# A change to a kernel

A Trainium2 kernel in Tile for eight cores. Each change is traced through the code before it is run; then its result is given, and at the end why.

## The inputs

From the reference program:

~~~python
kernel_name = 'mk_adj_resnorm_d1_adj_r2_2c1de7'
_drawn_inputs = setup_float32
def setup_float32(seed: int=0):
    np.random.seed(seed)
    _w = jnp.asarray
    def _rec_inputs():
        import jax
        import jax.numpy as jnp
        _gk = jax.random.key(0)
        x = -0.000929 + 1 * jax.random.normal(jax.random.fold_in(_gk, 1), (8192, 128), jnp.float32)
        _a = jax.random.bernoulli(jax.random.fold_in(_gk, 2), 0.000244141, (8192, 8192))
        _a = jnp.logical_or(_a, jnp.eye(8192, dtype=bool))
        _af = _a.astype(jnp.float32)
        _af = _af * jax.random.uniform(jax.random.fold_in(_gk, 3), (8192, 8192), jnp.float32, 0.05, 1)
        adj = _af
        return (x, adj)
    x, adj = _rec_inputs()
    def _L0_gnn_setup():
        import jax, jax.numpy as jnp
        import numpy as np
        N = 4096
        F_IN = 128
        F_OUT = 128
        key = jax.random.key(0)
        k1, k2, k3, k4 = jax.random.split(key, 4)
        x = jax.random.normal(k1, (N, F_IN), dtype=jnp.float32)
        adjacency = jax.random.uniform(k2, (N, N), dtype=jnp.float32)
        W = jax.random.normal(k3, (F_OUT, F_IN), dtype=jnp.float32) * (1.0 / np.sqrt(F_IN))
        b = jax.random.normal(k4, (F_OUT,), dtype=jnp.float32) * 0.01
        return {'x': x, 'adjacency': adjacency, 'W': W, 'b': b}
    _L0_gnn_all = _L0_gnn_setup()
    _L0_gnn_in = {k: v for k, v in _L0_gnn_all.items() if k in ('W', 'b')}
    del _L0_gnn_all
    return {'x': x, 'adj': adj, 'L0_gnn_W': _L0_gnn_in['W'], 'L0_gnn_b': _L0_gnn_in['b']}
def setup_float32(seed=0):
    import zlib
    import numpy as np
    out = dict(_drawn_inputs(seed))
    spreads = {}
    factors = {'L0_gnn_b': 6.437}
    for name, (base, spread) in spreads.items():
        noise = np.random.default_rng([zlib.crc32(name.encode()), seed]).standard_normal(out[name].shape)
        drawn = base * np.exp(spread * noise) if base else spread * noise
        out[name] = jnp.asarray(drawn.astype(out[name].dtype))
    for name, factor in factors.items():
        out[name] = (out[name] * factor).astype(out[name].dtype)
    return out
def setup_inputs():
    return {k: jnp.asarray(v).astype(jnp.bfloat16) for k, v in setup_float32(0).items()}
~~~

## The kernel

This version passes the check below.

~~~python
import concourse.bass as bass
from concourse import mybir
from concourse.masks import make_identity
F32 = mybir.dt.float32
BF = mybir.dt.bfloat16
ALU = mybir.AluOpType
ACTF = mybir.ActivationFunctionType
ET = mybir.EngineType
AX = mybir.AxisListType.X
def input_shard_spec():
    return {"adj": (("core_a", "core_b", "hbm"), None)}
def kernel(tc, ins, outs):
    nc = tc.nc
    adj, x, w, b = ins["adj"], ins["x"], ins["L0_gnn_W"], ins["L0_gnn_b"]
    out = outs[0]
    GROUPS = [list(range(8))]
    NT = 8
    DVE_ROWS = {1: (), 2: (1,), 3: (1,), 4: (1,), 5: (1,), 6: (1,), 7: (1, 3)}
    with tc.sbuf_pool(name="const", bufs=1) as const, tc.sbuf_pool(
        name="big", bufs=1
    ) as big, tc.tile_pool(name="ps", bufs=1, space=bass.MemoryType.PSUM) as ps, tc.manual_schedule(
        engines={ET.PE, ET.DVE, ET.Activation, ET.Pool}
    ):
        xn = big.tile([128, 32, 2, 128], BF, name="xn", tag="at7")
        wn = const.tile([128, 128], BF, name="wn")
        nc.scalar.dma_start(out=wn[:], in_=w[:, :])
        bt = const.tile([128, 128], BF, name="bt")
        nc.scalar.dma_start(out=bt[:], in_=b[None, :].to_broadcast([128, 128]))
        pid = nc.scalar.partition_id()
        xo = const.tile([128, 8, 128], BF, name="xo")
        nc.scalar.dma_start(
            out=xo[:].rearrange("p (u b) f -> p u b f", u=4),
            in_=x[bass.ds(pid * 1024, 1024), :].rearrange("(u p b) f -> p u b f", u=4, b=2),
        )
        av = adj[:, :].rearrange("(u h i r b) (g c) -> u b h g r i c", u=4, h=2, i=2, b=2, g=4)
        xv = x[:, :].rearrange("(R v k c b) f -> v R c k (b f)", R=8, v=2, k=16, b=2)
        for v in range(2):
            for R in range(8):
                nc.sync.dma_start(
                    out=xn[R * 16 : (R + 1) * 16, v * 16 : (v + 1) * 16].rearrange("c k b f -> c k (b f)"),
                    in_=xv[v, R],
                )
        nat = {}
        for t in range(NT):
            for h in range(2):
                an = big.tile([128, 2, 2048], BF, name=f"an{t}_{h}", tag="nat", bufs=4)
                for g in range(4):
                    nc.sync.dma_start(out=an[g * 32 : (g + 1) * 32], in_=av[t // 2, t % 2, h, g])
                nat[t, h] = an
        idf = const.tile([128, 128], F32, name="idf")
        make_identity(nc, idf[:])
        idb = const.tile([128, 128], BF, name="idb")
        nc.vector.tensor_copy(idb[:], idf[:])
        sel = const.tile([128, 4, 32], F32, name="sel")
        nc.vector.tensor_copy(sel[:, 0, :], idf[:, 0:32])
        for g in range(1, 4):
            nc.vector.tensor_tensor(
                out=sel[:, 0, :], in0=sel[:, 0, :], in1=idf[:, g * 32 : (g + 1) * 32], op=ALU.add
            )
        for i in range(1, 4):
            nc.vector.tensor_copy(sel[:, i, :], sel[:, 0, :])
        imask = const.tile([128, 4], F32, name="imask")
        nc.vector.tensor_reduce(out=imask[:], in_=idf[:].rearrange("p (i r) -> p i r", r=32), axis=AX, op=ALU.add)
        onec = const.tile([128, 1], BF, name="onec")
        nc.vector.memset(onec[:], 1.0)
        epsc = const.tile([128, 1], F32, name="epsc")
        nc.vector.memset(epsc[:], 1e-5)
        warm = const.tile([128, 1], F32, name="warm")
        nc.scalar.activation(out=warm[:], in_=epsc[:], func=ACTF.Abs_reciprocal_sqrt)
        S = big.tile([128, 32, 2, 128], BF, name="S")
        Sv = S[:].rearrange("p k b f -> p (k b) f")
        xnv = xn[:].rearrange("p k b f -> p (k b) f")
        So = const.tile([128, 8, 128], F32, name="So")
        AT = [big.tile([128, 32, 128], F32, name=f"at{t}", tag=f"at{t}") for t in range(NT)]
        atb = [a[:].bitcast(BF).rearrange("p k (i b) -> p k i b", b=2) for a in AT]
        recv = [const.tile([128, 8], F32, name=f"recv{t}") for t in range(NT)]
        sq = [const.tile([16, 8], F32, name=f"sq{t}") for t in range(NT)]
        part = [const.tile([128, 4], F32, name=f"part{t}") for t in range(NT)]
        deg1 = const.tile([128, 8], F32, name="deg1")
        dinvc = const.tile([128, 8], F32, name="dinvc")
        junkA = const.tile([128, 2048], BF, name="junkA")
        junkD = const.tile([128, 1024], BF, name="junkD")
        wT = const.tile([128, 128], BF, name="wT")
        Y = {}
        def y_bank(h):
            Y[h] = ps.tile([128, 2, 128], F32, name=f"Yt{h}", tag=f"Y{h}", padded_shape=[128, 4, 128])
        def s_stage(blocks, between):
            tps, xts = {}, {}
            N = len(blocks)
            def head(n):
                if n < N:
                    tps[n] = ps.tile([128, 8, 128], BF, name="tp", tag=f"Y{n % 2}")
                    for q in range(8):
                        nc.tensor.transpose(tps[n][:, q, :], blocks[n][0][:, q, :], idb[:])
            def evac(n):
                if n < N:
                    xts[n] = const.tile([128, 8, 128], BF, name="xt", bufs=2)
                    nc.scalar.copy(
                        xts[n][:].rearrange("p a f -> p (a f)").bitcast(F32),
                        tps[n][:].rearrange("p a f -> p (a f)").bitcast(F32),
                    )
            head(0)
            head(1)
            evac(0)
            for n, (_, dst) in enumerate(blocks):
                evac(n + 1)
                for h in range(2):
                    sp = ps.tile([128, 4, 128], F32, name="sp", tag=("Y2", "st0", "Y3", "st1")[2 * (n % 2) + h])
                    for q in range(4):
                        nc.tensor.matmul(
                            sp[:, q, :], lhsT=xts[n][:, h * 4 + q, :], rhs=wT[:],
                            start=q == 0, stop=q == 3, skip_group_check=True,
                        )
                    bias = bt[:].unsqueeze(1).to_broadcast([128, 4, 128])
                    if h:
                        nc.vector.tensor_tensor(out=dst[:, 4:8], in0=sp[:], in1=bias, op=ALU.add)
                    else:
                        st = const.tile([128, 4, 128], F32, name="st", bufs=2)
                        nc.scalar.copy(st[:], sp[:])
                        nc.gpsimd.tensor_tensor(out=dst[:, 0:4], in0=st[:], in1=bias, op=ALU.add)
                head(n + 2)
                if n in between:
                    between[n]()
        first = [True] * 4
        def main(t, s, last=False):
            u, bb = s // 2, s % 2
            for n in range(8):
                nc.tensor.matmul(
                    Y[t // 2][:, t % 2, :], lhsT=atb[t][:, 8 * u + n, :, bb], rhs=S[:, 8 * u + n, bb, :],
                    start=first[t // 2], stop=last and n == 7, skip_group_check=True,
                )
                first[t // 2] = False
        def transposes(t, h, which=3):
            for i in (2 * h, 2 * h + 1):
                if not which & (1 << i % 2):
                    continue
                src = nat[t, h][:].bitcast(F32)[:, i % 2, :]
                nc.vector.transpose(
                    AT[t][:, :, i * 32 : (i + 1) * 32].rearrange("p k (a c) -> p k a c", a=2),
                    src.rearrange("p (a k c) -> p k a c", a=2, c=16),
                )
        def rowsums(t, h):
            if t == 0:
                return
            a = nat[t, h]
            for i in (2 * h, 2 * h + 1):
                acc = part[t][:, i : i + 1]
                if i in DVE_ROWS[t]:
                    nc.vector.scalar_tensor_tensor(
                        out=junkD[:], in0=a[:, i % 2, 0:1024], scalar=1.0, in1=a[:, i % 2, 1024:2048],
                        op0=ALU.mult, op1=ALU.add, accum_out=acc,
                    )
                else:
                    nc.scalar.activation(out=junkA[:], in_=a[:, i % 2, :], func=ACTF.Copy, accum_out=acc)
        def rs_pe(t):
            rc = ps.tile([128, 1], F32, name="rc", tag="sm", bufs=2)
            for k in range(64):
                nc.tensor.matmul(
                    rc[:], lhsT=atb[t][:, k // 2, :, k % 2], rhs=onec[:], start=k == 0, stop=k == 63
                )
            dc = const.tile([128, 1], F32, name="dc")
            nc.scalar.copy(dc[:], rc[:])
            nc.scalar.activation(out=part[t][:], in_=imask[:], func=ACTF.Copy, scale=dc[:])
        def exchange(t):
            rp = ps.tile([16, 4, 2], F32, name="rp", tag="sm", bufs=2)
            for hh in range(2):
                nc.tensor.matmul(
                    rp[:, :, hh], lhsT=sel[:, 0, hh * 16 : hh * 16 + 16], rhs=part[t][:], start=True, stop=True
                )
            nc.scalar.activation(out=sq[t][:], in_=rp[:].rearrange("p a b -> p (a b)"), func=ACTF.Abs_reciprocal_sqrt, bias=1.0)
            cc.remote_dma_broadcast_einops(
                recv[t][:], sq[t][:], remote_sem=cc.sems[t], repeat="R p f -> S (R p) f"
            )
            cc.wait_inc(cc.sems[t], 16, acquire=[recv[t][:]])
        def own_deg(t):
            cp = ps.tile([128, 4], F32, name="cp", tag="sm", bufs=2)
            nc.tensor.matmul(cp[:], lhsT=sel[:].rearrange("p i r -> p (i r)"), rhs=part[t][:], start=True, stop=True)
            junk4 = const.tile([128, 4], F32, name="junk4", bufs=2)
            nc.vector.scalar_tensor_tensor(
                out=junk4[:], in0=cp[:], scalar=1.0, in1=imask[:], op0=ALU.add, op1=ALU.mult,
                accum_out=deg1[:, t : t + 1],
            )
        def own_scale(lo, hi):
            nc.scalar.activation(out=dinvc[:, lo:hi], in_=deg1[:, lo:hi], func=ACTF.Abs_reciprocal_sqrt)
        def own_term(t):
            for _ in range(2):
                nc.gpsimd.tensor_tensor(
                    out=So[:, t, :], in0=So[:, t, :], in1=dinvc[:, t : t + 1].to_broadcast([128, 128]), op=ALU.mult
                )
            nc.gpsimd.tensor_tensor(out=So[:, t, :], in0=So[:, t, :], in1=xo[:, t, :], op=ALU.add)
        def scale(s):
            u, bb = s // 2, s % 2
            if s < NT - 1:
                for k in (0, 4):
                    sl = S[:, 8 * u + k : 8 * u + k + 4, bb, :]
                    nc.gpsimd.tensor_tensor(
                        out=sl, in0=sl, in1=recv[s][:, k : k + 4].unsqueeze(2).to_broadcast([128, 4, 128]),
                        op=ALU.mult,
                    )
            else:
                for k in range(8):
                    sl = S[:, 8 * u + k, bb, :]
                    nc.vector.tensor_scalar(
                        out=sl, in0=sl, scalar1=recv[s][:, k : k + 1], scalar2=None, op0=ALU.mult
                    )
        with tc.collective(replica_groups=GROUPS, shared_outs=[r[:] for r in recv], sems=NT) as cc:
            tp = ps.tile([128, 8, 128], BF, name="tp", tag="Y0")
            nc.tensor.transpose(tp[:, 0, :], wn[:], idb[:])
            nc.vector.tensor_copy(wT[:], tp[:, 0, :])
            blocks = [(xnv[:, n * 8 : n * 8 + 8], Sv[:, n * 8 : n * 8 + 8]) for n in range(8)]
            s_stage(
                blocks + [(xo[:], So[:])],
                {5: lambda: transposes(0, 0, 1), 6: lambda: transposes(0, 0, 2)},
            )
            for h in range(4):
                y_bank(h)
            transposes(0, 1)
            rs_pe(0)
            exchange(0)
            for t in range(NT):
                units = [(i, t - 1) for i in range(t)] + [(t, s) for s in range(t)]
                scale(t)
                if t < NT - 1:
                    rowsums(t + 1, 0)
                    transposes(t + 1, 0)
                own_deg(t)
                if t in (3, 6):
                    own_scale(t - 3 + t // 6, t + 1)
                if t >= 4:
                    own_term(t - 4)
                if t < NT - 1:
                    rowsums(t + 1, 1)
                    transposes(t + 1, 1)
                cut = len(units) - min(3, len(units))
                for un in units[:cut]:
                    main(*un)
                if t < NT - 1:
                    exchange(t + 1)
                for un in units[cut:]:
                    main(*un)
            own_scale(7, 8)
            for t in range(4, 8):
                own_term(t)
        ga = [big.tile([128, 8, 512], BF, name=f"ga{h}", tag="nat", bufs=4) for h in range(2)]
        ov = out[:, :].rearrange("(R u p b) f -> p R u (b f)", R=8, u=4, b=2)
        sums = const.tile([128, 8], F32, name="sums")
        nmean = const.tile([128, 8], F32, name="nmean")
        ssq = const.tile([128, 8], F32, name="ssq")
        rstd = const.tile([128, 8], F32, name="rstd")
        yo = const.tile([128, 8, 128], BF, name="yo")
        junkE = const.tile([128, 128], F32, name="junkE")
        with tc.collective(replica_groups=GROUPS, shared_outs=[g[:] for g in ga], sems=4) as cc2:
            for u in range(4):
                q = slice(2 * u, 2 * u + 2)
                for t in (2 * u, 2 * u + 1):
                    main(t, NT - 1, last=True)
                for t in (2 * u, 2 * u + 1):
                    nc.vector.scalar_tensor_tensor(
                        out=So[:, t, :], in0=Y[u][:, t % 2, :], scalar=dinvc[:, t : t + 1], in1=So[:, t, :],
                        op0=ALU.mult, op1=ALU.add, accum_out=sums[:, t : t + 1],
                    )
                nc.vector.tensor_scalar(
                    out=nmean[:, q], in0=sums[:, q], scalar1=-1.0 / 128, scalar2=None, op0=ALU.mult
                )
                for t in (2 * u, 2 * u + 1):
                    nc.scalar.activation(
                        out=junkE[:], in_=So[:, t, :], func=ACTF.Square, bias=nmean[:, t : t + 1],
                        accum_out=ssq[:, t : t + 1],
                    )
                nc.scalar.activation(
                    out=rstd[:, q], in_=ssq[:, q], func=ACTF.Abs_reciprocal_sqrt, scale=1.0 / 128, bias=epsc[:]
                )
                for t in (2 * u, 2 * u + 1):
                    nc.vector.tensor_scalar(
                        out=yo[:, t, :], in0=So[:, t, :], scalar1=nmean[:, t : t + 1], scalar2=rstd[:, t : t + 1],
                        op0=ALU.add, op1=ALU.mult,
                    )
                dst = ga[u // 2][:].rearrange("p R (v q) -> p R v q", v=2)[:, :, u % 2, :]
                cc2.remote_dma_broadcast_einops(
                    dst, yo[:, q, :].rearrange("p t f -> p (t f)"), remote_sem=cc2.sems[u], repeat="R p f -> S p R f"
                )
                cc2.wait_inc(cc2.sems[u], 16, acquire=[dst])
                nc.sync.dma_start(out=ov[:, :, u, :], in_=dst)
~~~

## The check

Each version is built for the chip and then run in the instruction-level simulator with its race detector on. The run must end, and the outputs must be finite and agree with the reference within bounds. A version can fail by a data race, a semaphore race, a deadlock, NaN or inf, wrong values, a read of memory that it has not written, or a refusal by the build. The simulator fills memory that was never written with NaN and refuses most reads of bytes that still belong to an earlier tile. Tile gives a tile its slot at its first write; tiles of one tag take their slots in the order in which the code first writes them, while other ready work may be reordered; a deadlock over slots is found when the kernel is built. The race detector takes semaphore waits and drains, with what follows from them, as order. Queue order serves between TensorE's matmuls and transposes, except in the row-tile case below; on another engine it does not order a compute instruction's write after an earlier compute instruction's read, whatever the distance. It also counts as data races, when nothing orders them, two engines on one PSUM bank and 32-partition quadrant, reads included; two matmuls from different row tiles of one tiling mode into one bank and quadrant; and two Pool instructions in which different Q7 cores both read or both write the same 16 partitions, the cores being counted from each operand's start partition. A wait on an engine's compute instruction covers its earlier compute instructions. Most reads of SBUF or PSUM bytes last written under another tensor's name are refused, padding included.

## Change 1, to the kernel above

~~~diff
--- before.py
+++ after.py
@@ -15,7 +15,8 @@
     out = outs[0]
     GROUPS = [list(range(8))]
     NT = 8
-    DVE_ROWS = {1: (), 2: (1,), 3: (1,), 4: (1,), 5: (1,), 6: (1,), 7: (1, 3)}
+    NPE = 3
+    DVE_ROWS = {3: (1,), 4: (1,), 5: (1,), 6: (1,), 7: (1, 3)}
     with tc.sbuf_pool(name="const", bufs=1) as const, tc.sbuf_pool(
         name="big", bufs=1
     ) as big, tc.tile_pool(name="ps", bufs=1, space=bass.MemoryType.PSUM) as ps, tc.manual_schedule(
@@ -44,8 +45,9 @@
         for t in range(NT):
             for h in range(2):
                 an = big.tile([128, 2, 2048], BF, name=f"an{t}_{h}", tag="nat", bufs=4)
-                for g in range(4):
-                    nc.sync.dma_start(out=an[g * 32 : (g + 1) * 32], in_=av[t // 2, t % 2, h, g])
+                for i in range(2):
+                    for g in range(4):
+                        nc.sync.dma_start(out=an[g * 32 : (g + 1) * 32, i], in_=av[t // 2, t % 2, h, g][:, i])
                 nat[t, h] = an
         idf = const.tile([128, 128], F32, name="idf")
         make_identity(nc, idf[:])
@@ -140,7 +142,7 @@
                     src.rearrange("p (a k c) -> p k a c", a=2, c=16),
                 )
         def rowsums(t, h):
-            if t == 0:
+            if t < NPE:
                 return
             a = nat[t, h]
             for i in (2 * h, 2 * h + 1):
@@ -158,7 +160,7 @@
                 nc.tensor.matmul(
                     rc[:], lhsT=atb[t][:, k // 2, :, k % 2], rhs=onec[:], start=k == 0, stop=k == 63
                 )
-            dc = const.tile([128, 1], F32, name="dc")
+            dc = const.tile([128, 1], F32, name="dc", bufs=2)
             nc.scalar.copy(dc[:], rc[:])
             nc.scalar.activation(out=part[t][:], in_=imask[:], func=ACTF.Copy, scale=dc[:])
         def exchange(t):
@@ -198,11 +200,15 @@
                         op=ALU.mult,
                     )
             else:
-                for k in range(8):
+                for k in range(5):
                     sl = S[:, 8 * u + k, bb, :]
                     nc.vector.tensor_scalar(
                         out=sl, in0=sl, scalar1=recv[s][:, k : k + 1], scalar2=None, op0=ALU.mult
                     )
+                sl = S[:, 8 * u + 5 : 8 * u + 8, bb, :]
+                nc.gpsimd.tensor_tensor(
+                    out=sl, in0=sl, in1=recv[s][:, 5:8].unsqueeze(2).to_broadcast([128, 3, 128]), op=ALU.mult
+                )
         with tc.collective(replica_groups=GROUPS, shared_outs=[r[:] for r in recv], sems=NT) as cc:
             tp = ps.tile([128, 8, 128], BF, name="tp", tag="Y0")
             nc.tensor.transpose(tp[:, 0, :], wn[:], idb[:])
@@ -223,22 +229,26 @@
                 if t < NT - 1:
                     rowsums(t + 1, 0)
                     transposes(t + 1, 0)
-                own_deg(t)
-                if t in (3, 6):
-                    own_scale(t - 3 + t // 6, t + 1)
-                if t >= 4:
-                    own_term(t - 4)
                 if t < NT - 1:
                     rowsums(t + 1, 1)
                     transposes(t + 1, 1)
+                if t:
+                    own_deg(t - 1)
+                if t == 4:
+                    own_scale(0, 4)
+                if t >= 4:
+                    own_term(t - 4)
                 cut = len(units) - min(3, len(units))
                 for un in units[:cut]:
                     main(*un)
+                if t + 1 < NPE:
+                    rs_pe(t + 1)
                 if t < NT - 1:
                     exchange(t + 1)
                 for un in units[cut:]:
                     main(*un)
-            own_scale(7, 8)
+            own_deg(7)
+            own_scale(4, 8)
             for t in range(4, 8):
                 own_term(t)
         ga = [big.tile([128, 8, 512], BF, name=f"ga{h}", tag="nat", bufs=4) for h in range(2)]
~~~

### Trace

1. Hunks in order.
 - (a) `NPE = 3`; keys 1 and 2 leave `DVE_ROWS`.
 - (b) Each `nat` tile is loaded by eight DMAs instead of four, one per `(i, g)`.
 - (c) `rowsums` returns for t < 3.
 - (d) `dc` takes `bufs=2`.
 - (e) `scale(7)`: five VectorE columns plus one Pool instruction over three columns.
 - (f) In the t loop `own_deg` runs for t-1 and later in the body; `own_scale(0, 4)` moves to t == 4; `rs_pe(t + 1)` is added for t = 0, 1; after the loop come `own_deg(7)` and `own_scale(4, 8)`. Tag `sm` (two banks) gets a new order.

2. (b) shapes. A shard has 1024 rows, so u·h·i·b = 32 leaves r = 32, and c = 8192/4 = 2048. `av[t // 2, t % 2, h, g]` is (r, i, c) = [32, 2, 2048], and `[:, i]` gives [32, 2048]. The destination `an[g * 32 : (g + 1) * 32, i]` is [32, 2048] bf16, with partitions in dim 0. For i = 0, 1 and g = 0..3 the eight pieces cover all 128 × 2 × 2048 elements exactly once. Each is a plain copy with 4 KiB runs on the sync queue, so nothing comes near the 65,535-descriptor limit that the Trainium skill gives for HWDGE. Tile derives the readers' waits from the bytes accessed, so `transposes` of one i waits on the DMAs that write it.

3. (a) and (c). Could `DVE_ROWS[1]` or `DVE_ROWS[2]` still be looked up? The lookup is in `rowsums`, below `if t < NPE: return`, so only t = 3..7 reach it and all five keys exist. The question then is who writes `part[1]` and `part[2]`. `rs_pe(t + 1)` runs under `if t + 1 < NPE`, at t = 0 and t = 1, which gives `rs_pe(1)` and `rs_pe(2)`; `rs_pe(0)` stays before the loop. Its last line writes all of `part[t][:]`, [128, 4]. Every `part` has one full set of writers before `exchange` of the same index.

4. Values of `rs_pe(1)`. 64 matmuls take `atb[1][:, k // 2, :, k % 2]`, [128, 128] bf16, against `onec` [128, 1], so 64 × 128 = 8192 columns are summed into fp32 `rc`. Partition p = i·32 + r holds the sum of row (i, r). `imask[p, i]` is 1 where p // 32 == i, so `part[p, i]` = rc[p] on that block and 0 elsewhere. In `exchange`, `sel[:, 0]` sums p over equal p % 32, giving rc[i·32 + r] at (r, i). The older form has `part[g·32 + r, i]` as a partial sum over g, and the same matmul adds the four g's. Both mean the same row sum, and `own_deg` reads them through the same `sel`. The layout does not depend on t.

5. Does `rs_pe(1)` read AT[1] complete? At t = 0 the body issues `transposes(1, 0)` and `transposes(1, 1)`, which write column blocks i = 0, 1 and 2, 3, before `rs_pe(1)`. At t = 1 AT[2] is filled likewise before `rs_pe(2)`. These are VectorE writes read by TensorE, so Tile puts a semaphore between them. AT[1] and AT[2] have tags of their own; only AT[7] shares with `xn`.

6. Does `start=k == 0` in the new `rc` harm the open Y sums? The skill's PSUM page limits the clear to the written bank and quadrants. `rc` sits in an `sm` bank and Y in banks Y0..Y3. Eight banks are in use: Y0..Y3, st0, st1 and two of `sm`. No bank is added.

7. Slots of `sm`, in first-write order: rc0, rp0, rc1, rp1, cp0, rc2, rp2, cp1, rp3, cp2, rp4, cp3, rp5, cp4, rp6, cp5, rp7, cp6, cp7. From rc1 on, each is taken here to reuse the bank of the tile two earlier, as it does if the banks are freed in this order.
 - cp0 waits for rc1, read by `nc.scalar.copy(dc[:], rc[:])` at t = 0.
 - rc2 waits for rp1, read by ScalarE's `sq[1]` activation.
 - rp2 waits for cp0, read by VectorE in `own_deg(0)`, issued earlier at t = 1.
 - Middle: cp3 waits for cp2, read at t = 3.
 - Last: cp7 waits for rp7, read at t = 6; cp6 waits for cp5, read at t = 6.
 Every reader precedes its waiter in the engines' written order, so no cycle appears. Bank reuse across engines goes through these releases, and two live tiles never share a bank.

8. (d) `dc` is first written three times, for t = 0, 1, 2. The third takes the first slot, whose reader is the `part[0]` activation, far earlier on ScalarE. Growth is 4 bytes per partition plus padding. As a rough total, `big` holds 128 + 16 + 32 = 176 KiB and `const` about 26 KiB, under 208 by more than 5 KiB.

9. (e) With s = 7, u = 3 and bb = 1: VectorE takes k = 24..28, and Pool `S[:, 29:32, 1, :]`, [128, 3, 128]. 5 + 3 = 8 columns with no overlap. `recv[s][:, 5:8].unsqueeze(2)` broadcasts to [128, 3, 128]. All operands are in SBUF and start at partition 0, so each Q7 core keeps to its own 16 partitions. Is Pool held until `recv[7]` has landed? `cc.wait_inc(cc.sems[t], 16, acquire=[recv[t][:]])` declares those bytes, and Tile makes each reader follow it, VectorE and Pool alike. S columns 24..31 were produced in `s_stage` by Pool (first four) and VectorE (last four); Pool's read of 29..31 crosses from VectorE, a tracked dependency. The only readers of (u = 3, bb = 1) are `main(t, NT - 1, last=True)` later, which depend on both writers.

10. (f) degrees. `own_deg(t - 1)` for t = 1..7 gives 0..6, then `own_deg(7)`: eight columns of `deg1`, each once. `own_scale(0, 4)` at t = 4 follows `own_deg(3)` in the same body, so columns 0..3 are written. `own_term(0..3)` at t = 4..7 reads `dinvc` 0..3. `own_scale(4, 8)` follows `own_deg(7)`, and `own_term(4..7)` comes after it. No column of `dinvc` is read before it is written, and each `So` tile gets its two multiplications and one add exactly once.

11. Could the fixed engine order lock up at t = 4? Pool: `scale(4)`, then `own_term(0)`, which needs ScalarE's `own_scale(0, 4)`, which needs VectorE's `own_deg(3)`, queued behind `transposes(5, 1)`. That needs DMAs into slots of `nat[3, h]`, whose readers ran at t = 2. The cp3 matmul stands before the mains on TensorE and needs only `part[3]` and its bank. At t = 0 `units` is empty, and `rs_pe(1)` waits on VectorE and, for its `sm` bank, on ScalarE's copy of rc0, and then feeds `exchange(1)`. All eight cores run the same sequence, and no wait was removed with the moved blocks. The chain ends at loads already free to run.

12. Weighing. No certain or possible fault was met. The riskiest new access is Pool's three-column scale of S beside VectorE's five, reading `recv[7]`; the `acquire=[recv[t][:]]` of `wait_inc` and the disjoint ranges 24..28 and 29..31 close it. The next riskiest is the new `sm` order, closed by the list in step 7. The forecast is that the version passes, with some doubt left for builder internals that are not printed.

Verdict before the run: it passes the check (chance of passing: 88 in 100).

### Result

The version passed the check.

## Why change 1 passed

A near version read memory that it had not written, or went out of bounds:

~~~text
concourse.bass_interp.WorkerFailure: Worker process crashed during simulation: 1 (exit code 1), 2 (exit code 1), 3 (exit code 1), 4 (exit code 1), 5 (exit code 1)
Worker 1 raised RuntimeError: Attempt to read data for sbuf tensor dinvc_332 (id: 68) accessed memory that's uninitialized
(The other workers' errors are in this exception's `raised`, and on stderr.)
~~~

From that version to this one:

~~~diff
--- before.py
+++ after.py
@@ -230,6 +230,4 @@
                     rowsums(t + 1, 0)
                     transposes(t + 1, 0)
-                if t >= 4:
-                    own_term(t - 4)
                 if t < NT - 1:
                     rowsums(t + 1, 1)
@@ -239,4 +237,6 @@
                 if t == 4:
                     own_scale(0, 4)
+                if t >= 4:
+                    own_term(t - 4)
                 cut = len(units) - min(3, len(units))
                 for un in units[:cut]:
~~~

The change moves the first write of `dinvc`. The old loop called `own_scale` already at `t` = 3, filling columns 0 to 3, so `own_term(0)` at `t` = 4 always found them. Now `own_deg(t - 1)` delivers column 3 of `deg1` only at `t` = 4, and `own_scale(0, 4)` runs in that same body. `own_term(t - 4)` also starts at `t` = 4, so correctness depends on the order of two lines in one iteration. In this version `own_scale(0, 4)` is written first.

The near version had `own_term(t - 4)` ahead of `own_deg(t - 1)` and `own_scale(0, 4)`. Its message names `dinvc` as uninitialized memory. The likely reader is the Pool multiply of `own_term(0)`, with `in1=dinvc[:, t : t + 1]`, since `own_term` is the only reader of `dinvc` inside the loop. The rule comes from the check and the code: dependencies are recorded as the code writes the instructions, so a read written before the only writer has nothing to wait for. At `t` = 5, 6 and 7 columns 1 to 3 are already filled, and columns 4 to 7 are written by `own_scale(4, 8)` before the closing loop.

The trace in hindsight. The forecast was right. Step 10 decided it: it placed `own_scale(0, 4)` after `own_deg(3)` and before `own_term(0)` at `t` = 4. Step 12 ranked the Pool scale of S and the `sm` order as riskiest, not this place. Step 9 is false in "Pool (first four) and VectorE (last four)" and in "Pool's read of 29..31 crosses from VectorE": a block of eight covers four k values times two b, so Pool wrote k = 24, 25, 28, 29 and VectorE 26, 27, 30, 31; only 30 and 31 cross. The finding survives. The `sm` list of step 7 recounts correctly. The pass settles the doubt about the build and slot order; the run itself was in the simulator, not on the chip.

To carry over. When a producer is postponed to the iteration in which its first consumer runs, check that the producing call is written before the consuming call in that iteration, and that the first trip reads only columns already written.
